# Attention pipeline re-banked: paired score matmuls over three PSUM banks, output projection in groups of four steps inside the PV bank, and a shared SBUF region for oT and the expert buffers

A Trainium2 kernel in raw Bass, reviewed for correctness before it was run.

## The reference

~~~python
import numpy as np
import jax
import jax.numpy as jnp
def _softmax(x, axis=-1):
    return jax.nn.softmax(x, axis=axis)
def _gelu(x):
    return jax.nn.gelu(x, approximate=True)
def _silu(x):
    return jax.nn.silu(x)
def _sigmoid(x):
    return jax.nn.sigmoid(x)
def _layernorm(x, axis=-1, eps=1e-05):
    m = jnp.mean(x, axis=axis, keepdims=True)
    v = jnp.var(x, axis=axis, keepdims=True)
    return (x - m) / jnp.sqrt(v + eps)
def _scatter_add(tgt, idx, src, axis=0):
    return tgt.at[idx].add(src)
def _segment_sum(src, seg, n):
    return jax.ops.segment_sum(src, seg, n)
kernel_name = 'mk_xattn_ffn_d1_seqx_r8_7d4d0a'
def setup_inputs(seed: int=0):
    np.random.seed(seed)
    _w = jnp.asarray
    def _rec_inputs():
        import jax
        import jax.numpy as jnp
        _rk = jax.random.key(seed)
        x = -0.0002928 + 1 * jax.random.normal(jax.random.fold_in(_rk, 1), (32, 128, 128), jnp.float32)
        _lenS = 128 - jax.random.randint(jax.random.fold_in(_rk, 7), (32,), 0, max(1, 128 // 4) + 1, jnp.int32)
        _lenS2 = 128 - jax.random.randint(jax.random.fold_in(_rk, 8), (32,), 0, max(1, 128 // 4) + 1, jnp.int32)
        _ctx_1024P = jax.random.normal(jax.random.fold_in(_rk, 11), (32, 16, 128), jnp.float32)
        _ctx_1024c = jax.random.dirichlet(jax.random.fold_in(_rk, 511), 0.3 * jnp.ones((16,), jnp.float32), (32, 128))
        _ctx_1024t = jnp.einsum('bsk,bkd->bsd', _ctx_1024c, _ctx_1024P)
        _ctx_1024t = _ctx_1024t * jax.lax.rsqrt(jnp.mean(jnp.square(_ctx_1024t)) + 1e-12) * 0.953939
        ctx_1024 = -1.39393e-06 + 0.999914 * (_ctx_1024t + 0.3 * jax.random.normal(jax.random.fold_in(_rk, 611), (32, 128, 128), jnp.float32))
        return (x, ctx_1024)
    x, ctx_1024 = _rec_inputs()
    def _L0_xattn_setup():
        import jax, jax.numpy as jnp
        import numpy as np
        HEADS = 16
        DIM_HEAD = 64
        key = jax.random.key(seed)
        k1, k2, k3, k4 = jax.random.split(key, 4)
        b, sq, skv, dim = (2, 256, 256, 128)
        inner = HEADS * DIM_HEAD
        return {'x_q': jax.random.normal(k1, (b, sq, dim), dtype=jnp.float32), 'x_kv': jax.random.normal(k2, (b, skv, dim), dtype=jnp.float32), 'W_qkv': jax.random.normal(k3, (dim, 3 * inner), dtype=jnp.float32) * dim ** (-0.5), 'W_out': jax.random.normal(k4, (inner, dim), dtype=jnp.float32) * inner ** (-0.5), 'b_out': jnp.zeros((dim,), dtype=jnp.float32)}
    _L0_xattn_all = _L0_xattn_setup()
    _L0_xattn_in = {k: v for k, v in _L0_xattn_all.items() if k in ('W_qkv', 'W_out', 'b_out')}
    del _L0_xattn_all
    def _L0_ffn_setup():
        import jax, jax.numpy as jnp
        import numpy as np
        B, S, H = (1, 128, 128)
        E = 128
        NEXP = 16
        TOPK = 2
        ALPHA = 1.702
        LIMIT = 7.0
        def _moe_forward(x, Wg, bg, Wgu, bgu, Wd, bd):
            b, s, h = x.shape
            xt = x.reshape(-1, h)
            logits = xt @ Wg.T + bg
            top_vals, top_idx = jax.lax.top_k(logits, TOPK)
            rw = jax.nn.softmax(top_vals.astype(jnp.float32), axis=-1).astype(xt.dtype)
            onehot = jax.nn.one_hot(top_idx, NEXP, dtype=xt.dtype)
            cw = jnp.einsum('tk,tke->te', rw, onehot)
            gu = jnp.einsum('th,ehf->tef', xt, Wgu) + bgu[None]
            gate = gu[..., ::2]
            up = gu[..., 1::2]
            gate = jnp.minimum(gate, LIMIT)
            up = jnp.clip(up, -LIMIT, LIMIT)
            glu = gate * jax.nn.sigmoid(gate * ALPHA)
            gated = (up + 1.0) * glu
            out_e = jnp.einsum('tef,efh->teh', gated, Wd) + bd[None]
            out = jnp.einsum('teh,te->th', out_e, cw)
            return out.reshape(b, s, h)
        key = jax.random.key(seed)
        ks = jax.random.split(key, 8)
        hidden_states = jax.random.normal(ks[0], (B, S, H), dtype=jnp.float32)
        Wg = jax.random.normal(ks[1], (NEXP, H), dtype=jnp.float32) / np.sqrt(H)
        bg = jax.random.normal(ks[2], (NEXP,), dtype=jnp.float32) * 0.01
        Wgu = jax.random.normal(ks[3], (NEXP, H, 2 * E), dtype=jnp.float32) / np.sqrt(H)
        bgu = jax.random.normal(ks[4], (NEXP, 2 * E), dtype=jnp.float32) * 0.01
        Wd = jax.random.normal(ks[5], (NEXP, E, H), dtype=jnp.float32) / np.sqrt(E)
        bd = jax.random.normal(ks[6], (NEXP, H), dtype=jnp.float32) * 0.01
        return {'hidden_states': hidden_states, 'Wg': Wg, 'bg': bg, 'Wgu': Wgu, 'bgu': bgu, 'Wd': Wd, 'bd': bd}
    _L0_ffn_all = _L0_ffn_setup()
    _L0_ffn_in = {k: v for k, v in _L0_ffn_all.items() if k in ('Wg', 'bg', 'Wgu', 'bgu', 'Wd', 'bd')}
    del _L0_ffn_all
    return {'x': x, 'ctx_1024': ctx_1024, 'L0_xattn_W_qkv': _L0_xattn_in['W_qkv'], 'L0_xattn_W_out': _L0_xattn_in['W_out'], 'L0_xattn_b_out': _L0_xattn_in['b_out'], 'L0_ffn_Wg': _L0_ffn_in['Wg'], 'L0_ffn_bg': _L0_ffn_in['bg'], 'L0_ffn_Wgu': _L0_ffn_in['Wgu'], 'L0_ffn_bgu': _L0_ffn_in['bgu'], 'L0_ffn_Wd': _L0_ffn_in['Wd'], 'L0_ffn_bd': _L0_ffn_in['bd']}
def reference(x, ctx_1024, L0_xattn_W_qkv, L0_xattn_W_out, L0_xattn_b_out, L0_ffn_Wg, L0_ffn_bg, L0_ffn_Wgu, L0_ffn_bgu, L0_ffn_Wd, L0_ffn_bd):
    import jax
    import jax.numpy as jnp
    def _L0_xattn_ref(x_q, x_kv, W_qkv, W_out, b_out):
        import jax, jax.numpy as jnp
        import numpy as np
        HEADS = 16
        DIM_HEAD = 64
        b, sq, dim = x_q.shape
        skv = x_kv.shape[1]
        inner = HEADS * DIM_HEAD
        scale = DIM_HEAD ** (-0.5)
        qkv = jnp.concatenate([x_q, x_kv], axis=1) @ W_qkv
        q, k, v = jnp.split(qkv, 3, axis=-1)
        q = q[:, :sq].reshape(b, sq, HEADS, DIM_HEAD).transpose(0, 2, 1, 3)
        k = k[:, sq:].reshape(b, skv, HEADS, DIM_HEAD).transpose(0, 2, 1, 3)
        v = v[:, sq:].reshape(b, skv, HEADS, DIM_HEAD).transpose(0, 2, 1, 3)
        dots = jnp.einsum('bhqd,bhkd->bhqk', q, k) * scale
        attn = jax.nn.softmax(dots, axis=-1)
        out = jnp.einsum('bhqk,bhkd->bhqd', attn, v)
        out = out.transpose(0, 2, 1, 3).reshape(b, sq, inner)
        return out @ W_out + b_out
    def _L0_ffn_ref(hidden_states, Wg, bg, Wgu, bgu, Wd, bd):
        import jax, jax.numpy as jnp
        import numpy as np
        B, S, H = (1, 128, 128)
        E = 128
        NEXP = 16
        TOPK = 2
        ALPHA = 1.702
        LIMIT = 7.0
        def _moe_forward(x, Wg, bg, Wgu, bgu, Wd, bd):
            b, s, h = x.shape
            xt = x.reshape(-1, h)
            logits = xt @ Wg.T + bg
            top_vals, top_idx = jax.lax.top_k(logits, TOPK)
            rw = jax.nn.softmax(top_vals.astype(jnp.float32), axis=-1).astype(xt.dtype)
            onehot = jax.nn.one_hot(top_idx, NEXP, dtype=xt.dtype)
            cw = jnp.einsum('tk,tke->te', rw, onehot)
            gu = jnp.einsum('th,ehf->tef', xt, Wgu) + bgu[None]
            gate = gu[..., ::2]
            up = gu[..., 1::2]
            gate = jnp.minimum(gate, LIMIT)
            up = jnp.clip(up, -LIMIT, LIMIT)
            glu = gate * jax.nn.sigmoid(gate * ALPHA)
            gated = (up + 1.0) * glu
            out_e = jnp.einsum('tef,efh->teh', gated, Wd) + bd[None]
            out = jnp.einsum('teh,te->th', out_e, cw)
            return out.reshape(b, s, h)
        return _moe_forward(hidden_states, Wg, bg, Wgu, bgu, Wd, bd)
    x = x + _L0_xattn_ref(_layernorm(x, axis=-1), ctx_1024, L0_xattn_W_qkv, L0_xattn_W_out, L0_xattn_b_out)
    x = x + _L0_ffn_ref(_layernorm(x, axis=-1), L0_ffn_Wg, L0_ffn_bg, L0_ffn_Wgu, L0_ffn_bgu, L0_ffn_Wd, L0_ffn_bd)
    return x
_drawn_inputs = setup_inputs
def setup_inputs(seed=0):
    import zlib
    import numpy as np
    out = dict(_drawn_inputs(seed))
    spreads = {'L0_xattn_b_out': (0.0, 0.1)}
    factors = {'L0_ffn_bgu': 8.0, 'L0_ffn_bd': 8.0}
    for name, (base, spread) in spreads.items():
        noise = np.random.default_rng([zlib.crc32(name.encode()), seed]).standard_normal(out[name].shape)
        drawn = base * np.exp(spread * noise) if base else spread * noise
        out[name] = jnp.asarray(drawn.astype(out[name].dtype))
    for name, factor in factors.items():
        out[name] = (out[name] * factor).astype(out[name].dtype)
    return out
~~~

## The kernel before

This version passed the check below.

Parts that the change does not touch are left out, as marked.

~~~python
from contextlib import ExitStack
import concourse.bass as bass
from concourse import mybir
F32 = mybir.dt.float32
F16 = mybir.dt.float16
I32 = mybir.dt.int32
U32 = mybir.dt.uint32
ALU = mybir.AluOpType
ACT = mybir.ActivationFunctionType
AX = mybir.AxisListType
P = 128
HI, LO = 0, 1
TOP = 16.0
TINY = 1e-30
EPS = 1e-5
ALPHA = 1.702
LIMIT = 7.0
NOWHERE = 1 << 20
def xattn_moe_kernel(nc, x, ctx, W_qkv, W_out, b_out, Wg, bg, Wgu, bgu, Wd, bd, out):
    NB, S, D = x.shape
    INNER = W_out.shape[0]
    NE = Wg.shape[0]
    DH = 64
    NH = INNER // DH
    PAIRS = NB // 2
    QUADS = NH // 4
    STEPS = 2 * QUADS
    ALLQ = PAIRS * STEPS
    TOK = NB * S
    ROOM = TOK + P
    ROW = P + 2
    BLOCKS = 2 * TOK // P + NE
    BPAIRS = BLOCKS // 2
    NBUF = 12
    NZ = 6
    VW = DH + 2
    assert S == P and D == P and NE == 16 and STEPS == 8 and BLOCKS == 80
    places = nc.dram_tensor("places", [NE * ROOM + P, ROW], F32, kind="Internal").ap()
    results = nc.dram_tensor("results", [2 * TOK, D], F32, kind="Internal").ap()
    bias_gu_rows = nc.dram_tensor("bias_gu_rows", [2, 2, NE * P], F16, kind="Internal").ap()
    bias_d_rows = nc.dram_tensor("bias_d_rows", [2, NE * P], F16, kind="Internal").ap()
    es = ExitStack()
    with es:
        def sb(name, shape, dt=F32):
            return es.enter_context(nc.sbuf_tensor(name, shape, dt))
        def sem(name):
            return es.enter_context(nc.semaphore(name))
        banks = [es.enter_context(nc.psum_tensor(f"bank{i}", [P, 512], F32)) for i in range(8)]
        score_bank = banks[0:2]
        pt_bank, o_bank, qk_bank, misc_bank, ot_bank, out_bank = banks[2:8]
        first_bank = (qk_bank, pt_bank)
        first_v_bank = (misc_bank, o_bank)
        choice = misc_bank[:, 0:4]
        place_all = misc_bank[:, 64:96].rearrange("p (j e) -> p j e", j=2)
        x_sb = sb("x_sb", [P, NB, D])
        ctx_sb = sb("ctx_sb", [P, NB, D])
        stage = sb("stage", [P, 4096])
        w_qkv = sb("w_qkv", [P, 2, 3 * INNER], F16)
        w_out = sb("w_out", [P, 2, 8, D], F16)
        w_gu = sb("w_gu", [P, 2, NE, 256], F16)
        w_d = sb("w_d", [P, 2, NE, D], F16)
        bias_gu = sb("bias_gu", [2, NE, 256], F16)
# ... lines 63 to 96 left out
        shift = sb("shift", [P, 2])
        under = sb("under", [P, 2])
        zeros = sb("zeros", [P, 512])
        qkf = sb("qkf", [P, 2, 512])
        qk = sb("qk", [P, 2, 2, 2, 8, 256], F16)
        v = sb("v", [P, 2, 2, 2, NH, VW], F16)
        qmax = sb("qmax", [P, 2, 4])
        nbias = sb("nbias", [P, 2, 4])
        probs = sb("probs", [P, 2, 4, P])
        pT = sb("pT", [P, 2, 2, 512], F16)
        rsum = sb("rsum", [P, 4])
        o_nat = sb("o_nat", [P, 4, 256])
        oT = sb("oT", [P, 2, 2, 256], F16)
        stats2 = sb("stats2", [P, 2, 6])
        mv2 = sb("mv2", [P, 2, 2])
        var_eps2 = sb("var_eps2", [P, 2])
        rstd2 = sb("rstd2", [P, 2])
        y = sb("y", [P, 2, D])
        yT = sb("yT", [P, 256])
        logits = sb("logits", [P, 2, NE])
        best = sb("best", [P, 2, 8])
        best_at = sb("best_at", [P, 2, 8], U32)
        egap = sb("egap", [P, 2])
        onehot = sb("onehot", [P, 4, NE])
        chosen16 = sb("chosen16", [P, 2, NE], F16)
        picked = sb("picked", [P, 4, NE])
        slots = sb("slots", [P, 2, 4], U32)
        denom = sb("denom", [P, 2])
        payload = sb("payload", [P, 2, 2, 2, ROW])
        bT = sb("bT", [P, 2, 2, 2, P], F16)
        gate = sb("gate", [P, 2, 2, P])
        up = sb("up", [P, 2, 2, P])
        sig = sb("sig", [P, 2, 2, P])
        glu = sb("glu", [P, 2, P])
        hidden = sb("hidden", [P, 2, 2, P])
        hT = sb("hT", [P, 2, 2, 256], F16)
        z = sb("z", [P, NZ, 2, P])
        blocks_f = sb("blocks_f", [P, 6, NE])
        blocks_i = sb("blocks_i", [P, NE], I32)
        table_f = sb("table_f", [P, 4])
        GROUPS = (BLOCKS + 2 + 5) // 6
        experts_row = sb("experts_row", [1, 6 * GROUPS])
        packing = sb("packing", [1, GROUPS])
        expert_groups = sb("expert_groups", [1, GROUPS], I32)
        block_starts = sb("block_starts", [1, P // 2], I32)
        first_starts = sb("first_starts", [1, P // 2])
        ends = sb("ends", [1, NE], I32)
# ... lines 144 to 166 left out
        def wait_alone(eng, name, value):
            wait(eng, name, value)
            if not isinstance(value, int):
                eng.sem_inc(s["carrier"], 1)
        def live(p, r, lag):
            return not isinstance(p, int) or 0 <= p * STEPS + r - lag < ALLQ
        def pair_live(q):
            return not isinstance(q, int) or 0 <= q < PAIRS
        USES = {"YT": -2, "LG": -2, "V0": 1, "V1": 1, "RANK": -2, "PREP": 2, "V2": 1, "V3": 1}
        ORDER = list(USES)
        SPREADS = {(0, "LG"): (2, 1), (0, "RANK"): (3, 2), (PAIRS - 2, "PREP"): (5, 2)}
# ... lines 178 to 183 left out
        FIRST, LAST = 2, PAIRS - 2
        DIRECT = (1, 4)
        VIA = [t for t in range(8) if t not in DIRECT]
        def copied_before(q, t):
            return (q - 1) * len(VIA) + sum(k < t for k in VIA)
        def direct_before(q, t):
            return (q - 1) * len(DIRECT) + sum(k < t for k in DIRECT)
        def qk_item(par, t, half):
            which, blk = (t % 4) // 2, 4 * (t // 4) + 2 * (t % 2)
            return qk[:, par, which, half, blk:blk + 2, :]
# ... lines 194 to 196 left out
        STAGES = 5
# ... lines 198 to 226 left out
        def _(sp):
# ... lines 228 to 255 left out
            for half in range(2):
                sp.dma_start(bias_gu[half:half + 1].rearrange("o e (c f) -> o e c f", c=2),
                             bias_gu_rows[half:half + 1].rearrange("o c (e f) -> o e c f", e=NE)).then_inc(s["bias_in"], 16)
                sp.dma_start(bias_d[half:half + 1].rearrange("o e f -> o (e f)"), bias_d_rows[half:half + 1]).then_inc(s["bias_in"], 16)
            sp.wait_ge(s["blank_ok"], 2)
            sp.dma_start(places[NE * ROOM:NE * ROOM + P, :], blank[:, :]).then_inc(s["blank_in"], 16)
# ... lines 262 to 287 left out
        def _(act):
# ... lines 289 to 291 left out
            act.dma_start(bg_bc[:, :], bg.rearrange("(o d) -> o d", o=1).broadcast_to([P, NE])).then_inc(s["in_small"], 16)
            act.dma_start(wg_nat[:, :], Wg).then_inc(s["in_small"], 16)
            act.dma_start(bgu_sb[:, :], bgu.rearrange("e (k f) -> (e k) f", k=8)).then_inc(s["in_small"], 16)
            act.dma_start(bd_sb[:, :], bd.rearrange("e (k f) -> (e k) f", k=8)).then_inc(s["in_small"], 16)
# ... lines 296 to 307 left out
            for c in range(3):
                third = slice(c * INNER, (c + 1) * INNER)
                nc.scalar.activation(w_qkv[:, HI, third], stage[:, third], ACT.Copy, scale=scale_to[:, 0:1]).then_inc(s["w_hi"], 1)
                if c == 0:
                    act.wait_ge(s["prep_mm"], 1)
                    nc.scalar.activation(xT[:, 0, HI, :], misc_bank[:, :], ACT.Copy).then_inc(s["prep_hi"], 1)
                    scale_ctx(1)
            def copy_qk(q, par, t):
                wait(act, "qk_mm", q * 8 + t + 1)
                if t in DIRECT:
                    wait(act, "score_mm", q * 8 - 8)
                    nc.scalar.activation(qk_item(par, t, HI).rearrange("p i n -> p (i n)"), qk_bank[:, :],
                                         ACT.Copy).then_inc(s["act_high"], 1)
                else:
                    k = copied_before(q, t)
                    wait(act, "qk_split", k - 1)
                    nc.scalar.activation(qkf[:, k % 2, :], qk_bank[:, :], ACT.Copy).then_inc(s["qk_copied"], 1)
            def v_high(q, par, k, bank=misc_bank):
                wait(act, "v_mm", q * 4 + k + 1)
                wait(act, "pv_mm", q * 8 - 12 + 4 * (k // 2))
                nc.scalar.activation(v[:, par, HI, k // 2, 8 * (k % 2):8 * (k % 2) + 8, 0:DH],
                                     bank[:, :].rearrange("p (h d) -> p h d", h=8), ACT.Copy).then_inc(s["v_hi"], 1)
            for t in range(8):
                act.wait_ge(s["qk_mm"], t + 1)
                nc.scalar.activation(qk_item(0, t, HI).rearrange("p i n -> p (i n)"), first_bank[t % 2][:, :],
                                     ACT.Copy).then_inc(s["first_high"], 1)
                if t >= 4:
                    v_high(0, 0, t - 4, first_v_bank[t % 2])
                if t == 5:
                    act.wait_ge(s["prep_mm"], 2)
                    nc.scalar.activation(xT[:, 1, HI, :], ot_bank[:, :], ACT.Copy).then_inc(s["prep_hi"], 1)
            exp_scale, bias_scale = act.alloc_register("exp_scale"), act.alloc_register("bias_scale")
            act.wait_ge(s["factors"], 1)
# ... lines 341 to 351 left out
                                         scale=scale_to[:, 3:4]).then_inc(s["d_hi"], 1)
                k = gu_chunk(p, r)
                if k is not None:
                    act.wait_ge(s["scales2"], 2)
                    e4, half = slice(4 * (k % 4), 4 * (k % 4) + 4), k // 4
                    nc.scalar.activation(w_gu[:, HI, e4, half * P:(half + 1) * P], gu_stage[:, half, e4], ACT.Copy,
                                         scale=scale_to[:, 5:6]).then_inc(s["gu_hi"], 1)
            def steps(p, par):
                for r in range(STEPS):
                    n = p * STEPS + r
                    if live(p, r, 6):
                        wait(act, "ot_mm", n - 5)
                        wait(act, "out_mm", n - 7)
                        nc.scalar.activation(oT[:, r % 2, HI, :], ot_bank[:, 0:256], ACT.Copy).then_inc(s["ot_hi"], 1)
                    if live(p, r, 1):
                        b = (r + 1) % 2
                        wait(act, "qmax_ok", n)
                        nc.scalar.activation(nbias[:, b, :], qmax[:, b, :], ACT.Copy, scale=bias_scale).then_inc(s["nbias_ok"], 1)
                        wait(act, "nbias_ok", n)
                        wait(act, "pt_mm", n - 2)
                        for k in range(4):
                            last = nc.scalar.activation(probs[:, b, k, :], score_bank[b][:, k * P:(k + 1) * P],
                                                        ACT.Exp, bias=nbias[:, b, k:k + 1], scale=exp_scale)
                        last.then_inc(s["exp_ok"], 1)
                    if r == (4 if p == PAIRS + 1 else 5) and pair_live(p - 2):
                        wait(act, "best_ok", p * 2 - 2)
                        wait(act, "wgt2_ok", p - 2)
                        for j in range(2):
                            nc.scalar.activation(egap[:, j:j + 1], best[:, j, 0:1], ACT.Exp, bias=best[:, j, 1:2],
                                                 scale=-1.0).then_inc(s["egap_ok"], 1)
                    if live(p, r, 2):
                        wait(act, "pt_mm", n - 1)
                        wait(act, "pv_mm", n - 3)
                        nc.scalar.activation(pT[:, r % 2, HI, :], pt_bank[:, :], ACT.Copy).then_inc(s["pt_hi"], 1)
                    if pair_live(p + 1):
                        copy_qk(p + 1, 1 - par, r)
# ... lines 388 to 393 left out
                    if ORDER[r] == "PREP" and pair_live(p + 2):
                        wait(act, "prep_mm", p + 3)
                        nc.scalar.activation(xT[:, par, HI, :], misc_bank[:, :], ACT.Copy).then_inc(s["prep_hi"], 1)
                    if ORDER[r] == "YT" and pair_live(p - 2):
                        wait(act, "yT_mm", p - 1)
                        nc.scalar.activation(yT[:, :], misc_bank[:, 0:256], ACT.Copy).then_inc(s["misc_free"], 1)
                    if isinstance(p, int):
                        weights_high(p, r)
# ... lines 402 to 405 left out
            def expert_steps(q, u, i):
# ... lines 407 to 412 left out
                if block_live(q, 0):
                    wait(act, "t_mm", q + 1)
                    wait(act, "gu_mm", q - 1)
                    nc.scalar.activation(bT[:, u % 2].rearrange("p a b c -> p (a b c)"), t_bank[u % 2][:, 0:512],
                                         ACT.Copy).then_inc(s["t_ok"], 1)
                if block_live(q, 3):
                    wait(act, "ht_mm", q - 2)
                    wait(act, "d_mm", q - 4)
                    nc.scalar.activation(hT[:, (u + 1) % 2, HI, :], ht_bank[(u + 1) % 2][:, 0:256], ACT.Copy).then_inc(s["ht_hi"], 1)
                if block_live(q, 1):
                    wait(act, "gate_ok", q)
                    wait(act, "glu_ok", q - 2)
                    nc.scalar.activation(sig[:, (u + 1) % 2], gate[:, (u + 1) % 2], ACT.Sigmoid, scale=ALPHA).then_inc(s["sig_ok"], 1)
            over_blocks(act, expert_steps)
            for g in range(NB // 4):
# ... lines 428 to 431 left out
        def _(pool):
            nc.gpsimd.memset(ident[:, :], 0.0).then_inc(s["zeroed"], 1)
            nc.gpsimd.memset(ident16[:, :], 0.0).then_inc(s["zeroed"], 1)
            nc.gpsimd.memset(ones16[:, :], 1.0).then_inc(s["zeroed"], 1)
# ... lines 436 to 444 left out
            nc.gpsimd.memset(v[:, :, HI, :, :, DH:VW], 1.0).then_inc(s["ones_v"], 1)
            nc.gpsimd.memset(v[:, :, LO, :, :, DH:VW], 0.0).then_inc(s["ones_v"], 1)
            def inverse_root(ready, count, mean_var, ve, rs, done, adds):
                wait_alone(pool, ready, count)
# ... lines 449 to 471 left out
            def split_qk(q, par, t):
# ... lines 473 to 475 left out
                if t == 0:
                    wait(pool, "score_mm", q * 8 - 8)
                nc.gpsimd.tensor_tensor(qk_item(par, t, HI), each, zeros[:, :].rearrange("p (i n) -> p i n", i=2),
                                        ALU.add).then_inc(s["qk_high"], 1)
                wait(pool, "qk_high", k + 1)
                nc.gpsimd.tensor_tensor(qk_item(par, t, LO), each, qk_item(par, t, HI), ALU.subtract).then_inc(s["qk_split"], 1)
            inverse_root("stat_agg", 4, mv, var_eps, rstd, "rstd_ok", 2)
            pool.wait_ge(s["in_small"], 16 * 5)
# ... lines 484 to 551 left out
        def _(dve):
# ... lines 553 to 566 left out
            def row_maxima(bank, n):
# ... lines 568 to 570 left out
                dve.wait_ge(s["row_max_ok"], spreads[0])
                nc.vector.tensor_scalar(diag[0:n, 0:n], ident[0:n, 0:n], row_max[0:n, 0:1], None, ALU.mult).then_inc(s["diag_ok"], 1)
                dve.wait_ge(s["spread_mm"], spreads[0])
            def make_scales(a, b, name):
# ... lines 575 to 584 left out
            def prep_rows(q):
                wait(dve, "rstd_ok", q + 1)
                wait(dve, "prep_mm", q)
                for j in range(2):
                    nc.vector.tensor_scalar(xhat[:, 0, j, :], x_sb[:, q * 2 + j, :], mv[:, j, 0:1], rstd[:, j:j + 1],
                                            ALU.subtract, ALU.mult).then_inc(s["xhat_ok"], 1)
            def prep_low(q, par, bank=misc_bank):
                wait(dve, "prep_hi", q + 1)
                nc.vector.tensor_tensor(xT[:, par, LO, :], bank[:, :], xT[:, par, HI, :], ALU.subtract).then_inc(s["misc_free"], 1)
            def v_low(q, par, k, bank=misc_bank):
                wait(dve, "v_hi", q * 4 + k + 1)
                heads = slice(8 * (k % 2), 8 * (k % 2) + 8)
# ... lines 597 to 635 left out
            for t in range(4, 8):
                first_low(t)
                if t == 4:
                    link(nc.vector.tensor_tensor(fac[:, 4:5], fac[:, 1:2], scale_from[:, 0:1], ALU.mult))
                    link(nc.vector.tensor_scalar(fac[:, 0:1], fac[:, 4:5], DH ** -0.5, None, ALU.mult))
                    nc.vector.tensor_scalar(fac[:, 2:3], fac[:, 4:5], -DH ** -0.5, None, ALU.mult).then_inc(s["factors"], 1)
                v_low(0, 0, t - 4, first_v_bank[t % 2])
                if t == 5:
                    prep_low(1, 1, ot_bank)
            def largest_of(p, item):
                first, n = SPREADS[p, item]
                row_maxima(misc_bank, n)
                nc.vector.tensor_reduce(top[:, first:first + 1], misc_bank[:, P:P + n], AX.X, ALU.max).then_inc(s["misc_free"], 1)
                dve.wait_ge(s["misc_free"], misc_before(p, item) + 1)
            def with_bias(p, item):
                a = SPREADS[p, item][0]
                largest_of(p, item)
                make_scales(a, a + 1, "scales2")
                dve.wait_ge(s["scales2"], 1 if a == 3 else 2)
            def split(hi, lo, src, scale):
                link(nc.vector.tensor_scalar(hi, src, scale, None, ALU.mult))
                nc.vector.scalar_tensor_tensor(out=lo, in0=src, scalar=scale, in1=hi,
                                               op0=ALU.mult, op1=ALU.subtract).then_inc(s["bias_half"], 1)
            dve.wait_ge(s["in_small"], 16 * 5)
            b_up = bgu_sb[:, :].rearrange("p (f c) -> p f c", c=2)[:, :, 1]
            link(nc.vector.tensor_scalar(b_up, b_up, 1.0, None, ALU.add))
            dve.wait_ge(s["wgT_mm"], 1)
            nc.vector.tensor_copy(wg_T[:, :], out_bank[:, 0:NE]).then_inc(s["wgT_ok"], 1)
            def weights_low(p, r):
                if (p, r) == (0, 0):
                    dve.wait_ge(s["in_wo"], 16 * 8)
                    magnitude(2, stage[:, 3 * INNER:4096])
                    largest_of(0, "LG")
                    make_scales(2, 3, "scales")
                    dve.wait_ge(s["scales"], 2)
                    link(nc.vector.tensor_tensor(fac[:, 3:4], fac[:, 1:2], scale_from[:, 2:3], ALU.mult))
                if (p, r) == (0, 2):
                    dve.wait_ge(s["wo_hi"], 1)
                    nc.vector.scalar_tensor_tensor(out=w_out[:, LO].rearrange("p b n -> p (b n)"), in0=stage[:, 3 * INNER:4096],
                                                   scalar=scale_to[:, 2:3], in1=w_out[:, HI].rearrange("p b n -> p (b n)"),
                                                   op0=ALU.mult, op1=ALU.subtract).then_inc(s["wo_lo"], 1)
                if (p, r) == (0, 3):
                    dve.wait_ge(s["in_wd"], 16)
# ... lines 679 to 699 left out
                k = gu_chunk(p, r)
                if k is not None:
                    e4, half = slice(4 * (k % 4), 4 * (k % 4) + 4), k // 4
                    dve.wait_ge(s["gu_hi"], k + 1)
                    nc.vector.scalar_tensor_tensor(out=w_gu[:, LO, e4, half * P:(half + 1) * P], in0=gu_stage[:, half, e4],
                                                   scalar=scale_to[:, 5:6], in1=w_gu[:, HI, e4, half * P:(half + 1) * P],
                                                   op0=ALU.mult, op1=ALU.subtract).then_inc(s["gu_lo"], 1)
            def steps(p, par):
                for r in range(STEPS):
                    n = p * STEPS + r
                    if live(p, r, 6):
                        wait(dve, "ot_hi", n - 5)
                        nc.vector.tensor_tensor(oT[:, r % 2, LO, :], ot_bank[:, 0:256], oT[:, r % 2, HI, :],
                                                ALU.subtract).then_inc(s["ot_lo"], 1)
                    if live(p, r, 0):
                        wait(dve, "score_mm", n + 1)
                        nc.vector.tensor_reduce(qmax[:, r % 2, :], score_bank[r % 2][:, :].rearrange("p (h k) -> p h k", h=4),
                                                AX.X, ALU.max).then_inc(s["qmax_ok"], 1)
                    if r in (2, 6) and pair_live(p - 1):
                        j = r // 4
                        wait(dve, "out_mm", p * 8 - 4 + 4 * j)
                        wait(dve, "x_bias", p * 2)
                        row = x_sb[:, p * 2 - 2 + j, :]
                        nc.vector.scalar_tensor_tensor(out=row, in0=out_bank[:, 0:P], scalar=fac[:, 3:4], in1=row,
                                                       op0=ALU.mult, op1=ALU.add).then_inc(s["x1_ok"], 1)
                    if r == 2 and pair_live(p - 2):
                        wait_alone(dve, "misc_free", misc_before(p, "V0"))
                        wait(dve, "egap_ok", p * 2 - 4)
                        for j in range(2):
                            nc.vector.max(best[:, j, :], logits[:, j, :]).then_inc(s["best_ok"], 1)
                    if r == 6 and pair_live(p - 1):
                        for j in range(2):
                            wait_alone(dve, "x1_ok", p * 2 - 1 + j)
                            nc.vector.bn_stats(stats2[:, j, :], x_sb[:, p * 2 - 2 + j, :]).then_inc(s["stat2"], 1)
                    if live(p, r, 2):
                        wait(dve, "pt_hi", n - 1)
                        nc.vector.tensor_tensor(pT[:, r % 2, LO, :], pt_bank[:, :], pT[:, r % 2, HI, :],
                                                ALU.subtract).then_inc(s["pt_lo"], 1)
                    if live(p, r, 3):
                        wait(dve, "pv_mm", n - 2)
                        nc.vector.reciprocal(rsum[:, :], o_bank[:, 0:4 * (DH + 1)].rearrange("p (h w) -> p h w", h=4)[:, :, DH]).then_inc(s["rsum_ok"], 1)
                    if pair_live(p + 1) and r in DIRECT:
                        wait(dve, "act_high", direct_before(p + 1, r) + 1)
# ... lines 743 to 772 left out
                    if live(p, r, 3):
                        wait(dve, "rsum_ok", n - 2)
                        wait(dve, "ot_mm", n - 6)
                        nc.vector.tensor_tensor(o_nat[:, (r - 3) % 4, :].rearrange("p (h d) -> p h d", h=4),
                                                o_bank[:, 0:4 * (DH + 1)].rearrange("p (h w) -> p h w", h=4)[:, :, 0:DH],
                                                rsum[:, :].unsqueeze(2).to_broadcast([P, 4, DH]), ALU.mult).then_inc(s["o_ok"], 1)
                    if ORDER[r] == "RANK" and pair_live(p - 2):
                        wait(dve, "rank_mm", p - 1)
                        now = next_place[:, par, :]
                        nc.vector.tensor_tensor(place_all, misc_bank[:, 0:2 * NE].rearrange("p (j e) -> p j e", j=2),
                                                now.unsqueeze(1).to_broadcast([P, 2, NE]), ALU.add).then_inc(s["place_ok"], 1)
                        nc.vector.tensor_tensor(next_place[:, 1 - par, :], misc_bank[:, 2 * NE:3 * NE], now, ALU.add).then_inc(s["next_ok"], 1)
                        wait(dve, "place_ok", p - 1)
                        nc.vector.tensor_tensor(picked[:, :, :].rearrange("p (j k) e -> p j k e", j=2),
# ... lines 787 to 832 left out
            link(nc.vector.tensor_scalar(table_f[:, 1:2], table_f[:, 1:2], float(NE * ROOM // P), None, ALU.min))
            nc.vector.tensor_scalar(table_f[:, 0:1], table_f[:, 0:1], float(NE - 1), None, ALU.min).then_inc(s["table_cols"], 1)
            dve.wait_ge(s["table_mm"], 1)
            starts = table_bank[0:1, P:2 * P].rearrange("o (b t) -> o b t", t=2)
# ... lines 837 to 848 left out
            def expert_steps(q, u, i):
                if block_live(q, 2):
                    wait(dve, "sig_ok", q - 1)
                    wait(dve, "h_ok", q - 2)
                    nc.vector.tensor_tensor(glu[:, :, :], gate[:, u % 2], sig[:, u % 2], ALU.mult).then_inc(s["glu_ok"], 1)
                    wait(dve, "glu_ok", q - 1)
                    wait(dve, "ht_mm", q - 3)
                    nc.vector.scalar_tensor_tensor(out=hidden[:, u % 2], in0=up[:, u % 2], scalar=1.0 - LIMIT,
                                                   in1=glu[:, :, :], op0=ALU.max, op1=ALU.mult).then_inc(s["h_ok"], 1)
                if block_live(q, 1):
# ... lines 859 to 861 left out
                    bank = gu_bank[b][:, :].rearrange("p (t c f) -> p t c f", t=2, c=2)
                    nc.vector.tensor_scalar(gate[:, b], bank[:, :, 0, :], scale_from[:, 5:6], LIMIT, ALU.mult, ALU.min).then_inc(s["gate_ok"], 1)
                    nc.vector.tensor_scalar(up[:, b], bank[:, :, 1, :], scale_from[:, 5:6], 1.0 + LIMIT, ALU.mult, ALU.min).then_inc(s["up_ok"], 1)
                if block_live(q, 3):
                    wait(dve, "ht_hi", q - 2)
# ... lines 867 to 877 left out
        def _(pe):
            def three(dst, a_hi, a_lo, b_hi, b_lo, start=True, stop=True):
                nc.tensor.matmul(dst, a_hi, b_hi, start=start, stop=False)
                nc.tensor.matmul(dst, a_hi, b_lo, start=False, stop=False)
                return nc.tensor.matmul(dst, a_lo, b_hi, start=False, stop=stop)
            def prep(q, bank=misc_bank):
                wait(pe, "xhat_ok", q * 2 + 2)
                wait(pe, "ctx_ok", q + 1)
# ... lines 886 to 888 left out
                last.then_inc(s["prep_mm"], 1)
            def project_qk(q, par, t, bank=qk_bank):
                which, blk = (t % 4) // 2, 4 * (t // 4) + 2 * (t % 2)
                src = slice(which * 256, which * 256 + 256)
# ... lines 893 to 904 left out
                last.then_inc(s["qk_mm"], 1)
            def project_v(par, k, bank=misc_bank):
                tok = slice(256 + (k // 2) * P, 256 + (k // 2) * P + P)
                cols = slice(2 * INNER + (k % 2) * 512, 2 * INNER + (k % 2) * 512 + 512)
                three(bank[:, :], xT[:, par, HI, tok], xT[:, par, LO, tok], w_qkv[:, HI, cols], w_qkv[:, LO, cols]
                      ).then_inc(s["v_mm"], 1)
            spreads = [0]
            def spread(bank, first, n):
                spreads[0] += 1
                pe.wait_ge(s["absmax"], first + n)
                nc.tensor.transpose(bank[0:n, 0:P], largest[:, first:first + n], ident[:, :]).then_inc(s["largest_mm"], 1)
                pe.wait_ge(s["diag_ok"], spreads[0])
                nc.tensor.matmul(bank[:, P:P + n], ones2[0:n, :], diag[0:n, 0:n], start=True, stop=True).then_inc(s["spread_mm"], 1)
            pe.wait_ge(s["consts"], 7)
            spread(score_bank[0], 0, 2)
            pe.wait_ge(s["in_small"], 16 * 5)
            nc.tensor.transpose(out_bank[:, 0:NE], wg_nat[:, :], ident[0:NE, 0:NE]).then_inc(s["wgT_mm"], 1)
            prep(0)
            wait(pe, "misc_free", 1)
            for t in range(8):
                pe.wait_ge(s["w_lo"], min(t // 2 + 1, 3))
                project_qk(0, 0, t, first_bank[t % 2])
                if t >= 4:
                    wait(pe, "misc_free", max(t - 4, 1))
                    project_v(0, t - 4, first_v_bank[t % 2])
                if t == 5:
                    prep(1, ot_bank)
            pe.wait_ge(s["ones_v"], 2)
            def scores(par, r, n):
                j, half, odd = r // 4, (r // 2) % 2, r % 2
                rows, tok = slice(64 * odd, 64 * odd + 64), slice(j * P, j * P + P)
                wait(pe, "exp_ok", n - 1)
                for k in range(4):
                    a = [qk[rows, par, 0, h, 4 * half + k, tok] for h in range(2)]
                    b = [qk[rows, par, 1, h, 4 * half + k, tok] for h in range(2)]
                    last = three(score_bank[r % 2][:, k * P:(k + 1) * P], a[HI], a[LO], b[HI], b[LO])
                last.then_inc(s["score_mm"], 1)
            def steps(p, par):
                for r in range(STEPS):
                    if isinstance(p, int) and (p, r) == (1, 0):
                        pe.wait_ge(s["wgT_ok"], 1)
                    n = p * STEPS + r
                    if live(p, r, 0):
                        if r in (0, 2):
                            if p == 0:
                                wait(pe, "first_split", 4 + 2 * r)
                            else:
                                wait(pe, "qk_split", copied_before(p, 4 + 2 * r))
                                wait(pe, "act_split", direct_before(p, 4 + 2 * r))
                        scores(par, r, n)
                    if live(p, r, 2):
                        wait(pe, "exp_ok", n - 1)
                        wait(pe, "pt_lo", n - 2)
                        for k in range(4):
                            last = nc.tensor.transpose(pt_bank[:, k * P:(k + 1) * P], probs[:, r % 2, k, :], ident[:, :])
# ... lines 960 to 978 left out
                                last = nc.tensor.matmul(misc_bank[:, at:at + NE], ones16[:, :], c0, start=False, stop=True)
                            last.then_inc(s["rank_mm"], 1)
                        elif item == "YT":
                            wait(pe, "y_ok", p * 2 - 2)
                            for j in range(2):
                                last = nc.tensor.transpose(misc_bank[:, j * P:(j + 1) * P], y[:, j, :], ident[:, :])
                            last.then_inc(s["yT_mm"], 1)
                        else:
                            for j in range(2):
                                last = nc.tensor.matmul(misc_bank[:, j * NE:(j + 1) * NE], yT[:, j * P:(j + 1) * P], wg_T[:, :],
                                                        start=True, stop=True)
                            last.then_inc(s["lg_mm"], 1)
                    if live(p, r, 3):
                        vp = par if r >= 3 else 1 - par
                        rr = (r - 3) % STEPS
                        j, half, odd = rr // 4, (rr // 2) % 2, rr % 2
                        wait(pe, "pt_lo", n - 2)
                        wait(pe, "o_ok", n - 3)
                        if r == 3 and isinstance(p, int) and p < 2:
                            wait(pe, "misc_free", 6 if p == 0 else misc_before(0, "V3") + 1)
                        for k in range(4):
                            head, tok = 8 * half + 2 * k + odd, slice(k * P, k * P + P)
                            last = three(o_bank[:, k * (DH + 1):(k + 1) * (DH + 1)], pT[:, (r + 1) % 2, HI, tok], pT[:, (r + 1) % 2, LO, tok],
                                         v[:, vp, HI, j, head, 0:DH + 1], v[:, vp, LO, j, head, 0:DH + 1])
                        last.then_inc(s["pv_mm"], 1)
                    if live(p, r, 5):
                        wait(pe, "o_ok", n - 4)
                        wait(pe, "ot_lo", n - 5)
                        for k in range(2):
                            last = nc.tensor.transpose(ot_bank[:, k * P:(k + 1) * P], o_nat[:, (r - 5) % 4, k * P:(k + 1) * P], ident[:, :])
                        last.then_inc(s["ot_mm"], 1)
                    if live(p, r, 6):
                        wait(pe, "ot_lo", n - 5)
                        if isinstance(p, int) and (p, r) == (0, 6):
                            pe.wait_ge(s["wo_lo"], 1)
                        if r % 4 == 2:
                            wait(pe, "x1_ok", p * 2 - 1 + r // 4)
                        for k in range(2):
                            blk = 2 * ((r - 6) % 4) + k
                            last = three(out_bank[:, 0:P], oT[:, r % 2, HI, k * P:(k + 1) * P], oT[:, r % 2, LO, k * P:(k + 1) * P],
                                         w_out[:, HI, blk, :], w_out[:, LO, blk, :], start=(blk == 0), stop=(blk == 7))
                        last.then_inc(s["out_mm"], 1)
            over_pairs(pe, steps)
            pe.wait_ge(s["table_cols"], 1)
            for c in range(2):
                last = nc.tensor.matmul(table_bank[0:1, c * P:(c + 1) * P], table_f[:, c:c + 1], ident[:, :], start=True, stop=True)
            last.then_inc(s["table_mm"], 1)
            def fill(bank, n):
                for k in range(n):
                    nc.tensor.matmul(bank[:, :], ones16[:, :], w_qkv[:, HI, 0:512], start=True, stop=True)
            fill(banks[2], 52)
            pe.wait_ge(s["table_ok"], 2)
            pe.wait_ge(s["gu_lo"], 8)
            pe.wait_ge(s["bias_in"], 16 * 4)
# ... lines 1033 to 1088 left out
_INS = ["x", "ctx_1024", "L0_xattn_W_qkv", "L0_xattn_W_out", "L0_xattn_b_out", "L0_ffn_Wg", "L0_ffn_bg",
        "L0_ffn_Wgu", "L0_ffn_bgu", "L0_ffn_Wd", "L0_ffn_bd"]
def kernel(**inputs):
# ... lines 1092 to 1097 left out
    for name in _INS:
        a = _np.ascontiguousarray(inputs[name])
        arrays[f"in_{name}_dram"] = a
        args.append(nc.dram_tensor(f"in_{name}_dram", a.shape, _mybir.dt.from_np(a.dtype), kind="ExternalInput").ap())
    shape = inputs["x"].shape
    args.append(nc.dram_tensor("out_0_dram", shape, _mybir.dt.float32, kind="ExternalOutput").ap())
# ... lines 1104 to 1107 left out
~~~

## The change

The change issues the scores of two successive steps together, alternating the 64-row halves of the PE array so that their matmuls can overlap, and rotates the results through three PSUM banks. The third bank comes from moving the output projection into columns 384:512 of `o_bank`, where it runs as one burst every four steps. `oT` grows to eight slots to hold the operands between bursts. Its space is shared with the expert-phase `gate`, `up`, `sig` and `hidden`, which are not live at the same time.

~~~diff
--- before.py
+++ after.py
@@ -45,10 +45,11 @@
             return es.enter_context(nc.sbuf_tensor(name, shape, dt))
         def sem(name):
             return es.enter_context(nc.semaphore(name))
         banks = [es.enter_context(nc.psum_tensor(f"bank{i}", [P, 512], F32)) for i in range(8)]
-        score_bank = banks[0:2]
-        pt_bank, o_bank, qk_bank, misc_bank, ot_bank, out_bank = banks[2:8]
+        score_bank = (banks[0], banks[1], banks[7])
+        pt_bank, o_bank, qk_bank, misc_bank, ot_bank = banks[2:7]
+        out_part = o_bank[:, 384:512]
         first_bank = (qk_bank, pt_bank)
         first_v_bank = (misc_bank, o_bank)
         choice = misc_bank[:, 0:4]
         place_all = misc_bank[:, 64:96].rearrange("p (j e) -> p j e", j=2)
@@ -105,9 +106,11 @@
         probs = sb("probs", [P, 2, 4, P])
         pT = sb("pT", [P, 2, 2, 512], F16)
         rsum = sb("rsum", [P, 4])
         o_nat = sb("o_nat", [P, 4, 256])
-        oT = sb("oT", [P, 2, 2, 256], F16)
+        shared = sb("shared", [P, 4, 512])
+        oT = shared[:, :, :].rearrange("p a b -> p (a b)").bitcast(F16).rearrange("p (s h n) -> p s h n", s=8, h=2)
+        gate, up, sig, hidden = (shared[:, k, :].rearrange("p (a b c) -> p a b c", a=2, b=2) for k in range(4))
         stats2 = sb("stats2", [P, 2, 6])
         mv2 = sb("mv2", [P, 2, 2])
         var_eps2 = sb("var_eps2", [P, 2])
         rstd2 = sb("rstd2", [P, 2])
@@ -123,13 +126,9 @@
         slots = sb("slots", [P, 2, 4], U32)
         denom = sb("denom", [P, 2])
         payload = sb("payload", [P, 2, 2, 2, ROW])
         bT = sb("bT", [P, 2, 2, 2, P], F16)
-        gate = sb("gate", [P, 2, 2, P])
-        up = sb("up", [P, 2, 2, P])
-        sig = sb("sig", [P, 2, 2, P])
         glu = sb("glu", [P, 2, P])
-        hidden = sb("hidden", [P, 2, 2, P])
         hT = sb("hT", [P, 2, 2, 256], F16)
         z = sb("z", [P, NZ, 2, P])
         blocks_f = sb("blocks_f", [P, 6, NE])
         blocks_i = sb("blocks_i", [P, NE], I32)
@@ -360,18 +359,18 @@
                 for r in range(STEPS):
                     n = p * STEPS + r
                     if live(p, r, 6):
                         wait(act, "ot_mm", n - 5)
-                        wait(act, "out_mm", n - 7)
-                        nc.scalar.activation(oT[:, r % 2, HI, :], ot_bank[:, 0:256], ACT.Copy).then_inc(s["ot_hi"], 1)
+                        wait(act, "out_mm", (n - 6) // 4 - 1)
+                        nc.scalar.activation(oT[:, (n - 6) % 8, HI, :], ot_bank[:, 0:256], ACT.Copy).then_inc(s["ot_hi"], 1)
                     if live(p, r, 1):
                         b = (r + 1) % 2
                         wait(act, "qmax_ok", n)
                         nc.scalar.activation(nbias[:, b, :], qmax[:, b, :], ACT.Copy, scale=bias_scale).then_inc(s["nbias_ok"], 1)
                         wait(act, "nbias_ok", n)
                         wait(act, "pt_mm", n - 2)
                         for k in range(4):
-                            last = nc.scalar.activation(probs[:, b, k, :], score_bank[b][:, k * P:(k + 1) * P],
+                            last = nc.scalar.activation(probs[:, b, k, :], score_bank[(n - 1) % 3][:, k * P:(k + 1) * P],
                                                         ACT.Exp, bias=nbias[:, b, k:k + 1], scale=exp_scale)
                         last.then_inc(s["exp_ok"], 1)
                     if r == (4 if p == PAIRS + 1 else 5) and pair_live(p - 2):
                         wait(act, "best_ok", p * 2 - 2)
@@ -659,9 +658,9 @@
             dve.wait_ge(s["in_small"], 16 * 5)
             b_up = bgu_sb[:, :].rearrange("p (f c) -> p f c", c=2)[:, :, 1]
             link(nc.vector.tensor_scalar(b_up, b_up, 1.0, None, ALU.add))
             dve.wait_ge(s["wgT_mm"], 1)
-            nc.vector.tensor_copy(wg_T[:, :], out_bank[:, 0:NE]).then_inc(s["wgT_ok"], 1)
+            nc.vector.tensor_copy(wg_T[:, :], score_bank[2][:, 0:NE]).then_inc(s["wgT_ok"], 1)
             def weights_low(p, r):
                 if (p, r) == (0, 0):
                     dve.wait_ge(s["in_wo"], 16 * 8)
                     magnitude(2, stage[:, 3 * INNER:4096])
@@ -708,20 +707,21 @@
                 for r in range(STEPS):
                     n = p * STEPS + r
                     if live(p, r, 6):
                         wait(dve, "ot_hi", n - 5)
-                        nc.vector.tensor_tensor(oT[:, r % 2, LO, :], ot_bank[:, 0:256], oT[:, r % 2, HI, :],
+                        nc.vector.tensor_tensor(oT[:, (n - 6) % 8, LO, :], ot_bank[:, 0:256], oT[:, (n - 6) % 8, HI, :],
                                                 ALU.subtract).then_inc(s["ot_lo"], 1)
                     if live(p, r, 0):
                         wait(dve, "score_mm", n + 1)
-                        nc.vector.tensor_reduce(qmax[:, r % 2, :], score_bank[r % 2][:, :].rearrange("p (h k) -> p h k", h=4),
+                        nc.vector.tensor_reduce(qmax[:, r % 2, :], score_bank[n % 3][:, :].rearrange("p (h k) -> p h k", h=4),
                                                 AX.X, ALU.max).then_inc(s["qmax_ok"], 1)
                     if r in (2, 6) and pair_live(p - 1):
                         j = r // 4
-                        wait(dve, "out_mm", p * 8 - 4 + 4 * j)
+                        wait(dve, "out_mm", p * 2 - 1 + j)
+                        wait(dve, "pv_mm", min(n - 3, ALLQ))
                         wait(dve, "x_bias", p * 2)
                         row = x_sb[:, p * 2 - 2 + j, :]
-                        nc.vector.scalar_tensor_tensor(out=row, in0=out_bank[:, 0:P], scalar=fac[:, 3:4], in1=row,
+                        nc.vector.scalar_tensor_tensor(out=row, in0=out_part, scalar=fac[:, 3:4], in1=row,
                                                        op0=ALU.mult, op1=ALU.add).then_inc(s["x1_ok"], 1)
                     if r == 2 and pair_live(p - 2):
                         wait_alone(dve, "misc_free", misc_before(p, "V0"))
                         wait(dve, "egap_ok", p * 2 - 4)
@@ -917,9 +917,9 @@
                 nc.tensor.matmul(bank[:, P:P + n], ones2[0:n, :], diag[0:n, 0:n], start=True, stop=True).then_inc(s["spread_mm"], 1)
             pe.wait_ge(s["consts"], 7)
             spread(score_bank[0], 0, 2)
             pe.wait_ge(s["in_small"], 16 * 5)
-            nc.tensor.transpose(out_bank[:, 0:NE], wg_nat[:, :], ident[0:NE, 0:NE]).then_inc(s["wgT_mm"], 1)
+            nc.tensor.transpose(score_bank[2][:, 0:NE], wg_nat[:, :], ident[0:NE, 0:NE]).then_inc(s["wgT_mm"], 1)
             prep(0)
             wait(pe, "misc_free", 1)
             for t in range(8):
                 pe.wait_ge(s["w_lo"], min(t // 2 + 1, 3))
@@ -930,22 +930,25 @@
                 if t == 5:
                     prep(1, ot_bank)
             pe.wait_ge(s["ones_v"], 2)
             def scores(par, r, n):
-                j, half, odd = r // 4, (r // 2) % 2, r % 2
-                rows, tok = slice(64 * odd, 64 * odd + 64), slice(j * P, j * P + P)
+                j, half = r // 4, (r // 2) % 2
+                tok = slice(j * P, j * P + P)
                 wait(pe, "exp_ok", n - 1)
+                if n == 2:
+                    pe.wait_ge(s["wgT_ok"], 1)
                 for k in range(4):
-                    a = [qk[rows, par, 0, h, 4 * half + k, tok] for h in range(2)]
-                    b = [qk[rows, par, 1, h, 4 * half + k, tok] for h in range(2)]
-                    last = three(score_bank[r % 2][:, k * P:(k + 1) * P], a[HI], a[LO], b[HI], b[LO])
-                last.then_inc(s["score_mm"], 1)
+                    for a, b in ((HI, HI), (HI, LO), (LO, HI)):
+                        for odd in range(2):
+                            rows = slice(64 * odd, 64 * odd + 64)
+                            mm = nc.tensor.matmul(score_bank[(n + odd) % 3][:, k * P:(k + 1) * P], qk[rows, par, 0, a, 4 * half + k, tok],
+                                                  qk[rows, par, 1, b, 4 * half + k, tok], start=(a, b) == (HI, HI), stop=(a, b) == (LO, HI))
+                            if k == 3 and (a, b) == (LO, HI):
+                                mm.then_inc(s["score_mm"], 1)
             def steps(p, par):
                 for r in range(STEPS):
-                    if isinstance(p, int) and (p, r) == (1, 0):
-                        pe.wait_ge(s["wgT_ok"], 1)
                     n = p * STEPS + r
-                    if live(p, r, 0):
+                    if r % 2 == 0 and live(p, r, 0):
                         if r in (0, 2):
                             if p == 0:
                                 wait(pe, "first_split", 4 + 2 * r)
                             else:
@@ -987,38 +990,41 @@
                             for j in range(2):
                                 last = nc.tensor.matmul(misc_bank[:, j * NE:(j + 1) * NE], yT[:, j * P:(j + 1) * P], wg_T[:, :],
                                                         start=True, stop=True)
                             last.then_inc(s["lg_mm"], 1)
+                    if live(p, r, 5):
+                        wait(pe, "o_ok", n - 4)
+                        wait(pe, "ot_lo", n - 5)
+                        for k in range(2):
+                            last = nc.tensor.transpose(ot_bank[:, k * P:(k + 1) * P], o_nat[:, (r - 5) % 4, k * P:(k + 1) * P], ident[:, :])
+                        last.then_inc(s["ot_mm"], 1)
+                    if r % 4 == 1 and live(p, r, 6):
+                        wait(pe, "ot_lo", n - 5)
+                        if p == 1:
+                            pe.wait_ge(s["wo_lo"], 1)
+                        wait(pe, "o_ok", min(n - 3, ALLQ))
+                        wait(pe, "x1_ok", p * 2 - 2 + r // 4)
+                        for m in range(n - 9, n - 5):
+                            for k in range(2):
+                                blk = 2 * (m % 4) + k
+                                last = three(out_part, oT[:, m % 8, HI, k * P:(k + 1) * P], oT[:, m % 8, LO, k * P:(k + 1) * P],
+                                             w_out[:, HI, blk, :], w_out[:, LO, blk, :], start=(blk == 0), stop=(blk == 7))
+                        last.then_inc(s["out_mm"], 1)
                     if live(p, r, 3):
                         vp = par if r >= 3 else 1 - par
                         rr = (r - 3) % STEPS
                         j, half, odd = rr // 4, (rr // 2) % 2, rr % 2
                         wait(pe, "pt_lo", n - 2)
                         wait(pe, "o_ok", n - 3)
+                        if r in (2, 6) and pair_live(p - 1):
+                            wait(pe, "x1_ok", p * 2 - 1 + r // 4)
                         if r == 3 and isinstance(p, int) and p < 2:
                             wait(pe, "misc_free", 6 if p == 0 else misc_before(0, "V3") + 1)
                         for k in range(4):
                             head, tok = 8 * half + 2 * k + odd, slice(k * P, k * P + P)
                             last = three(o_bank[:, k * (DH + 1):(k + 1) * (DH + 1)], pT[:, (r + 1) % 2, HI, tok], pT[:, (r + 1) % 2, LO, tok],
                                          v[:, vp, HI, j, head, 0:DH + 1], v[:, vp, LO, j, head, 0:DH + 1])
                         last.then_inc(s["pv_mm"], 1)
-                    if live(p, r, 5):
-                        wait(pe, "o_ok", n - 4)
-                        wait(pe, "ot_lo", n - 5)
-                        for k in range(2):
-                            last = nc.tensor.transpose(ot_bank[:, k * P:(k + 1) * P], o_nat[:, (r - 5) % 4, k * P:(k + 1) * P], ident[:, :])
-                        last.then_inc(s["ot_mm"], 1)
-                    if live(p, r, 6):
-                        wait(pe, "ot_lo", n - 5)
-                        if isinstance(p, int) and (p, r) == (0, 6):
-                            pe.wait_ge(s["wo_lo"], 1)
-                        if r % 4 == 2:
-                            wait(pe, "x1_ok", p * 2 - 1 + r // 4)
-                        for k in range(2):
-                            blk = 2 * ((r - 6) % 4) + k
-                            last = three(out_bank[:, 0:P], oT[:, r % 2, HI, k * P:(k + 1) * P], oT[:, r % 2, LO, k * P:(k + 1) * P],
-                                         w_out[:, HI, blk, :], w_out[:, LO, blk, :], start=(blk == 0), stop=(blk == 7))
-                        last.then_inc(s["out_mm"], 1)
             over_pairs(pe, steps)
             pe.wait_ge(s["table_cols"], 1)
             for c in range(2):
                 last = nc.tensor.matmul(table_bank[0:1, c * P:(c + 1) * P], table_f[:, c:c + 1], ident[:, :], start=True, stop=True)
~~~

## The check

The check is the build for the chip, then a run in the instruction-level simulator with its race detector on. The run must end, and the outputs must be finite and agree with the reference within bounds. The ways it can end:

A. it passes
B. a data race: two accesses to the same memory (SBUF, PSUM or DRAM) that nothing orders, a PSUM bank conflict among them
C. a semaphore race: a wait that different increments can meet, or an increment or clear that is not ordered with a wait and can change what the wait sees
D. deadlock or hang: instructions wait on each other for ever, whether the build finds the cycle, the simulator stops, or the run times out
E. NaN or inf turns up in an output or on the way
F. wrong values: finite, but they differ from the reference by more than the check allows
G. a read of memory that was never written or still holds another tile's data, or an access out of bounds
H. the build refuses the kernel: no space, an operand or instruction that the hardware rules do not allow, or a check of the builder such as low-precision accumulation
I. the chip stops the program with an error

## The review, before the run

Write n = 8p + r. The order at risk is on the shared PSUM banks first, then the waits that used to be implied by one-step scores.

**Score banks.** At even n, PE writes banks n%3 and (n+1)%3 after `wait(pe, "exp_ok", n - 1)`, so exp(n-2) is done. Bank n%3 last held step n-3 and bank (n+1)%3 held step n-2; both are free. Step n-1, possibly still being read, is in the remaining bank. Each step's `score_mm` increment sits on its bank's last matmul, so 128 increments remain, in order. Within one pair of steps the two row tiles write different banks. Bank 7 first holds the `wg_nat` transpose; S(2) waits for `wgT_ok`.

**Lost implied order.** An odd S(i) no longer implies exp(i-2).
- qmax(i) overwrites the slot read by nbias(i-2). DVE's previous step waited for `pt_hi` of step i-3, which ACT issues after nbias(i-2). Closed, at i = 3 too.
- nbias(i) overwrites what exp(i-2) read. ACT's previous step waited for `pt_mm` i-1, and that transpose waited for `exp_ok` i-1. Closed.
- `probs` keeps its explicit `pt_mm` wait.

**o_bank shared by PV and OUT.** This deserves the least trust.
- OUT at r = 1 or 5 waits for `o_ok` n-3, so DVE has finished reading PV(n-4); PV(n-3) is issued after OUT.
- The residual read one step later, at DVE step n (r = 2 or 6), waits for `out_mm` and for `pv_mm` n-3, the PV issued after OUT.
- The next PV, at r = 2 or 6, waits for `x1_ok` 2p-1 + r//4, which is exactly that read. PE and DVE are never in the bank together.
- PV's `start` clears written-bits over the bank but keeps data (the Trainium skill, "PSUM — Partial Sum Buffer"). Columns 384:512 survive beside PV's 0:260. OUT's 24 matmuls are contiguous, so no foreign `start` lands inside the accumulation.

**Counts.** OUT is live for p = 1..16, twice each: `out_mm` is 2p-1 after r = 1 and 2p after r = 5, total 32. DVE waits for `p * 2 - 1 + j`, which matches. OUT's own `x1_ok` wait of 2p-2 + r//4 is the preceding residual. At p = 16, r = 5, n-3 = 130 is capped to 128. At (16, 6) the `pv_mm` wait of 131 is capped too.

**oT.** OUT at n reads m = n-9..n-6; n%4 = 1 makes this an aligned group, and `ot_lo` n-5 covers it. ACT writes slot m%8 after `out_mm` ≥ m//4 - 1, the group that read m-8. At n = 14 that is group 0, run at PE step 9.

**Deadlock.** OT and OUT now precede PV, but need `ot_lo` of step n-6 and `o_ok` of step n-4, and OUT also its own `x1_ok` and, at p = 1, `wo_lo`. Neither needs PV(n-3). The `x1_ok` wait before PV needs DVE work that depends on S(n) and on PE step n-1. The p = 0 weight spreads gain no earlier dependency.

**Shared SBUF.** 2048 F32 columns become 4096 F16, exactly 8·2·256. DVE writes `gate` only after its last residual waited for all OUT groups; ACT's `sig` follows `gate_ok`. The allocation shrinks by 2 KiB per partition.

**Indices and numerics.** r even keeps j and half equal for both scores; operand pairs are the same three products. `first_split`, `qk_split` and `act_split` cover the needed half for both steps. `wo_lo` is awaited at p = 1, the first OUT.

**Remaining doubt.** `score_bank[n % 3]` and `range(n - 9, n - 5)` need an integer p. The older `isinstance(p, int)` guards and `FIRST, LAST` hint at a symbolic loop, and `over_pairs` is not shown. The new code treats n as an integer consistently on every engine, so full unrolling is the likelier reading. A leftover `out_bank` or `out_mm` use in the omitted lines is the other unseen risk.

A 78%, B 5%, C 1%, D 4%, E 1%, F 3%, G 1%, H 6%, I 1%.

Forecast: A

## The result

The version passed the check. It also gave the right result on a Trainium2 chip.

## An earlier try

An earlier version of this change failed with a data race:

~~~text
PsumBankConflict: PSUM bank conflict (core 0): PE WRITE(bank3) and the earlier DVE READ(bank3) both use PSUM bank 3, partitions 0-31, and nothing orders them: the earlier instruction is DVE instruction #125 and engine PE is only synchronized with DVE instructions through #123. Two engines may not access one 2048-byte PSUM bank within the same 32-partition quadrant at the same time, reads included and whether or not their bytes overlap (here partitions 0-127 on DVE and 0-127 on PE): the bank is one single-ported RAM per partition and the hardware does not arbitrate. On trn2 the NEFF runs to completion and NRT reports TRAINIUM_NC_ERROR_TYPE_PSUM_COLLISION (NRT_EXEC_COMPLETED_WITH_ERR, code 1004), a colliding read can return corrupted data and a colliding Activation or DVE write is mostly dropped; measured for every pairing of a PE write, an Activation read or write and a DVE read or write in one block, clean across quadrants and across banks. Order the two with a semaphore wait, or put them on different banks. (neuron-cc's scheduler fences such pairs, in a pass concourse does not run; Tile serializes the accesses to each PSUM bank.)
[cut]
~~~

From that version to this one:

~~~diff
--- before.py
+++ after.py
@@ -1009,18 +1009,20 @@
                                 last = three(out_part, oT[:, m % 8, HI, k * P:(k + 1) * P], oT[:, m % 8, LO, k * P:(k + 1) * P],
                                              w_out[:, HI, blk, :], w_out[:, LO, blk, :], start=(blk == 0), stop=(blk == 7))
                         last.then_inc(s["out_mm"], 1)
                     if live(p, r, 3):
                         vp = par if r >= 3 else 1 - par
                         rr = (r - 3) % STEPS
                         j, half, odd = rr // 4, (rr // 2) % 2, rr % 2
                         wait(pe, "pt_lo", n - 2)
                         wait(pe, "o_ok", n - 3)
+                        if r in (2, 6) and pair_live(p - 1):
+                            wait(pe, "x1_ok", p * 2 - 1 + r // 4)
                         if r == 3 and isinstance(p, int) and p < 2:
                             wait(pe, "misc_free", 6 if p == 0 else misc_before(0, "V3") + 1)
                         for k in range(4):
                             head, tok = 8 * half + 2 * k + odd, slice(k * P, k * P + P)
                             last = three(o_bank[:, k * (DH + 1):(k + 1) * (DH + 1)], pT[:, (r + 1) % 2, HI, tok], pT[:, (r + 1) % 2, LO, tok],
                                          v[:, vp, HI, j, head, 0:DH + 1], v[:, vp, LO, j, head, 0:DH + 1])
                         last.then_inc(s["pv_mm"], 1)
             over_pairs(pe, steps)
             pe.wait_ge(s["table_cols"], 1)
~~~

## Which parts matter

Each of these was run through the same check:

- the change without its part at lines 127 to 365 (from `gate = sb("gate", [P, 2, 2, P])`) of the kernel before: was refused by the build ("AssertionError: ran out of SBUF while allocating tensor z (dt.float32[128, 6, 2, 128]); need 6144B, have 2400B (base=226944, top=229344) /   line 1114, in kernel: xattn_moe_kernel(nc, *args) /   line 136, in xattn_moe_kernel: z = sb("z", [P, NZ, 2, P])")

## Why

**`o_bank` shared by PV and the output projection.** This is the riskiest place, and the earlier try decides it. `banks[2:7]` makes bank 3 `o_bank`, and the race was a PE write against an earlier DVE read there. The only difference to the passing version is this wait before PV:

`wait(pe, "x1_ok", p * 2 - 1 + r // 4)`

Take p = 1, r = 2, so n = 10.
- Without that line, PV(7) waits for `pt_lo` 8 and `o_ok` 7, both reached in DVE's step 9.
- The residual that reads `out_part` comes in DVE's step 10, after the `ot_lo` 5 that OT(5) on PE waits for, so no wait shown held PE back from it.
- With the line, PE waits for `x1_ok` 1, which is that residual's own increment. At r = 6 the value is 2, the second residual.

Columns 384:512 and 0:260 do not overlap. That is no defence, because the conflict is by bank and quadrant, as the message says.

The other directions are ordered as follows:
- OUT waits for `o_ok` n-3, so DVE has finished reading PV(n-4).
- The residual waits for `out_mm` and also for `wait(dve, "pv_mm", min(n - 3, ALLQ))`. PE issues PV(n-4) in the same bank after OUT, so `out_mm` does not cover it. For p < 16 the `score_mm` n+1 that DVE awaited just before does, as PE issues S(n) after that PV. At p = 16, r = 2 no scores are left, but DVE's `wait(dve, "pv_mm", n - 2)` in the step before asks for the same count, so by count the residual's own `pv_mm` wait looks redundant there too (not run).
- The caps matter at the tail. At p = 16, r = 5, n - 3 is 130, while `o_ok` ends at 128. Uncapped, PE would wait for ever (not run).

**Partial sums.** PV's `start` clears the written-bits of the whole bank, not the data (the Trainium skill, "PSUM — Partial Sum Buffer"). OUT's 24 matmuls are therefore issued as one run with no PV inside it. Spread over four steps as before, a PV's `start` would make the next projection matmul overwrite the partial sum (not run).

**Score banks.** At even n, PE writes banks n%3 and (n+1)%3 after `exp_ok` n-1. Step n-1, possibly still being read, is in the third bank. With two banks and the same wait, S(n+1) would write the bank that exp(n-1) may be reading (not run). Within one pair of steps the two row halves write different banks.

**oT slots.** ACT refills slot m%8 after `wait(act, "out_mm", (n - 6) // 4 - 1)`. With m = n - 6, this means that the group holding m-8 has been read. By count the `wait(act, "ot_mm", n - 5)` just before it gives the same order already, since PE issues that group's matmuls at least four steps before OT(m), so this wait looks redundant (not run).

**SBUF.** The run without the part from line 127 was refused: `z` needs 6144B with 2400B left. In that run `shared` (8192 bytes per partition) still exists, while `gate`, `up`, `sig` and `hidden` take another 8192. So, with the other buffers as they are, eight `oT` slots fit only because the expert buffers reuse the space. DVE writes `gate` after its last residual has waited for `out_mm` 32, and ACT writes `sig` after `gate_ok`.

**Not settled.** `over_pairs` is not shown, so the pass shows that `n % 3` and `range(n - 9, n - 5)` were accepted, but not how p is unrolled. Apart from the `x1_ok` wait, none of these waits was removed in a run, so which of them are redundant is not shown. OUT's own `x1_ok` wait looks redundant by count, since the PV three steps earlier already waited for the same value.

## On a chip

By the result above, the version also gave the right result on a Trainium2 chip, so correctness there does not rest on the simulator alone. How far the two row halves of the score matmuls overlap on the chip, and whether that saves time, is shown by nothing above.

## The review in hindsight

The forecast was right, and the deciding step names the very line that the earlier try lacked: "The next PV, at r = 2 or 6, waits for `x1_ok` 2p-1 + r//4, which is exactly that read." The review marked `o_bank` as deserving the least trust, and the earlier race was in that bank.

It also checked the bank in three directions: OUT after DVE's PV read, the residual after the PV that follows OUT, and the next PV after the residual. Disjoint columns served it only for whether the data survives, not as ordering.

The SBUF accounting was correct as well. The run with a part left out shows that the sharing was needed for the build, a point that the review's "shrinks by 2 KiB per partition" does not bring out.

Its main open doubt, whether p is an integer, could not be settled from the lines printed. It handled that fairly, by keeping a chance for a build refusal and reasoning from the consistent use of n.

## What to carry to other kernels

When a result moves into spare columns of a PSUM bank that another stage uses, list every reader and writer of that bank and find a wait in each direction. Disjoint columns do not prevent a bank conflict. Check in particular the writer that follows a new read, for the earlier try failed on exactly that missing wait. An accumulation in such a bank must also not be interrupted by another group's `start` that touches the same quadrants, and a buffer that grows needs its SBUF space counted.
